# A change to a kernel

A Trainium2 kernel in raw Bass. Each change is traced through the code before it is run; then its result is given, and at the end why.

## The inputs

The reference program's inputs, by name, type and shape:

~~~text
L0_attn_hidden: float32 [4, 1024, 128]
L0_attn_Wk: float32 [32, 128]
L0_attn_Wv: float32 [32, 128]
L0_attn_Wq: float32 [32, 128]
L0_attn_Wo: float32 [128, 32]
L0_attn_ckw: float32 [32, 4]
L0_attn_ckb: float32 [32]
L0_attn_cvw: float32 [32, 4]
L0_attn_cvb: float32 [32]
L0_attn_cqw: float32 [32, 4]
L0_attn_cqb: float32 [32]
L0_attn_mW1: float32 [32, 32]
L0_attn_mW2: float32 [32, 32]
L0_attn_aW: float32 [32, 128]
L0_attn_ab: float32 [32]
L0_attn_eW: float32 [32, 128]
L0_attn_eb: float32 [32]
L0_attn_tW: float32 [32, 128]
L0_attn_tb: float32 [32]
L0_attn_norm_g: float32 [128]
L0_attn_gW: float32 [128, 128]
L0_attn_gb: float32 [128]
L0_ffn_Wqkv: float32 [6, 128, 3072]
L0_ffn_q_scale: float32 [6, 64]
L0_ffn_k_scale: float32 [6, 64]
L0_ffn_Wo: float32 [6, 1024, 128]
L0_ffn_ln_g: float32 [6, 128]
L0_ffn_ln_b: float32 [6, 128]
L0_ffn_W1: float32 [6, 128, 682]
L0_ffn_b1: float32 [6, 682]
L0_ffn_W2: float32 [6, 341, 128]
L0_ffn_b2: float32 [6, 128]
~~~

## The kernel

This version passes the check below. Parts that the changes do not touch are left out, as marked.

~~~python
from contextlib import ExitStack
import numpy as np
import concourse.bass as bass
from concourse import mybir
ALU = mybir.AluOpType
ACT = mybir.ActivationFunctionType
AX = mybir.AxisListType
F32 = mybir.dt.float32
BF16 = mybir.dt.bfloat16
P = 128
LN_EXP = "natural_log_exp_and_others"
SIGMOID = "sigmoid_and_others"
# ... lines 13 to 17 left out
    DH = q_scale.shape[1]
# ... lines 19 to 21 left out
    B = 4
    WIN = P // B
    NW = x_mid.shape[1] // DIM
    S = NW * WIN
# ... lines 26 to 32 left out
        def sb(name, shape, dt=F32):
            return ctx.enter_context(nc.sbuf_tensor(name, shape, dt))
# ... lines 35 to 47 left out
        ident = sb("ident", [P, P])
# ... lines 49 to 70 left out
    (XS, MS, w1, b1c, b2c, qks, ident, ones, spreadb, maskb, R0, R2, b6) = (e[k] for k in (
        "XS", "MS", "w1", "b1c", "b2c", "qks", "ident", "ones", "spreadb", "maskb", "R0", "R2", "b6"))
    DIM, DH, HALF, NW, HC, LAYERS, PAIRS, WIN, B = (e[k] for k in ("DIM", "DH", "HALF", "NW", "HC", "LAYERS", "PAIRS", "WIN", "B"))
# ... lines 74 to 77 left out
        def sb(name, shape, dt=F32):
            return ctx.enter_context(nc.sbuf_tensor(name, shape, dt))
        def sem(name):
            return nc.alloc_semaphore(name)
        X = sb("X0", [P, NW * DIM])
# ... lines 83 to 88 left out
        t_mm = sem("t_mm"); t_lo = sem("t_lo"); t_up = sem("t_up")
        loads(nc, e, dict(X=X, lng=lng, lnb=lnb, b1r=b1r, maskf=maskf, x_in=x_in, s_in=s_in, w1_in=w1_in, m_in=m_in))
        layer_norm(nc, dict(DIM=DIM, NW=NW, x_ready=None), X, None, "mid")
        block = ctx.enter_context(nc.Block())
        banks = [R0[:, 0:512], R0[:, 512:1024], R2[:, 0:512], R2[:, 512:1024]]
# ... lines 94 to 150 left out
    tab, wqkv, wo, w1, w2, b2c, qks, ident, center = (e[k] for k in (
        "tab", "wqkv", "wo", "w1", "w2", "b2c", "qks", "ident", "center"))
    DIM, DH, HALF, LAYERS = (e[k] for k in ("DIM", "DH", "HALF", "LAYERS"))
    X, lng, lnb, b1r, maskf, x_in, s_in, w1_in, m_in = (d[k] for k in (
        "X", "lng", "lnb", "b1r", "maskf", "x_in", "s_in", "w1_in", "m_in"))
# ... lines 156 to 188 left out
        def sb(name, shape, dt=F32):
            return ctx.enter_context(nc.sbuf_tensor(name, shape, dt))
# ... lines 191 to 238 left out
            def link(ins):
                steps[0] += 1
                ins.then_inc(v, 1)
                dve.wait_ge(v, steps[0])
# ... lines 243 to 279 left out
    XS, ident, R0, R2 = (e[k] for k in ("XS", "ident", "R0", "R2"))
# ... lines 281 to 284 left out
        X = ctx.enter_context(nc.sbuf_tensor("X", [P, NW * DIM], F32))
        x_tile = ctx.enter_context(nc.sbuf_tensor("x_tile", [P, 2, P], F32))
        gathered = nc.alloc_semaphore("f_gathered")
        t_mm = nc.alloc_semaphore("f_mm")
        t_ev = nc.alloc_semaphore("f_ev")
        banks = [R0[:, 0:512], R0[:, 512:1024], R2[:, 0:512], R2[:, 512:1024]]
# ... lines 291 to 313 left out
def stream(nc, e):
    (XS, MS, tab, wqkv, wo, w1, w1_now, w2, b1c, b2c, qks, ident, center, ones, spreadb, mask_now, maskb, R0, R2, R4, b6, b7) = (e[k] for k in (
        "XS", "MS", "tab", "wqkv", "wo", "w1", "w1_now", "w2", "b1c", "b2c", "qks", "ident", "center", "ones", "spreadb", "mask_now", "maskb",
        "R0", "R2", "R4", "b6", "b7"))
    DIM, DH, HALF, NW, HC, LAYERS, PAIRS, WIN, HEADS, INNER, TILES, B = (e[k] for k in (
        "DIM", "DH", "HALF", "NW", "HC", "LAYERS", "PAIRS", "WIN", "HEADS", "INNER", "TILES", "B"))
# ... lines 320 to 324 left out
    with ExitStack() as ctx:
        def sb(name, shape, dt=F32):
            return ctx.enter_context(nc.sbuf_tensor(name, shape, dt))
# ... lines 328 to 377 left out
        banks = lambda t: t.rearrange("p (r c k) -> p r c k", r=2, c=PAIRS)
# ... lines 379 to 392 left out
        def here(t, loop):
            return loop or 0 <= t < TILES
        def wait(eng, name, t, loop):
            if loop or t >= 0:
                eng.wait_ge(s[name], t + 1)
# ... lines 398 to 600 left out
        def _(dve):
# ... lines 602 to 623 left out
            def body(n, par, l=None):
# ... lines 625 to 654 left out
                if here(n - 4, l):
# ... lines 656 to 658 left out
                    for c in range(HC):
                        ins = dve.scalar_tensor_tensor(out=activated[:, c, :], in0=b7[:, c * P:(c + 1) * P],
# ... lines 661 to 757 left out
def memory(nc, hidden, proj, cols, mW1T, mW2T, mW2, WoT, gWT, norm_g, gb, mean_in, ident_in, x_mid):
    B, WIN = 4, P // 4
    DIM = gWT.shape[0]
    D = mW1T.shape[0]
    NW = hidden.shape[1] // DIM
    S = NW * WIN
    C = 64
    NC = S // C
    with ExitStack() as ctx:
        def sb(name, shape, dt=F32):
            return ctx.enter_context(nc.sbuf_tensor(name, shape, dt))
        Y = sb("Y", [P, NW * DIM])
        hT = sb("hT", [P, NW, P])
        big = sb("big", [P, 9, S])
# ... lines 772 to 777 stand in the diff
        banks = [first[:, :]] + [p[:, h:h + 512] for p in pairs for h in (0, 512)] + [final[:, :]]
        e = dict(locals())
        e.update(x_ready=None, out=x_mid)
        load_and_norm(nc, e)
        gates(nc, e)
        read = chunks(nc, ctx, e)
        e["RT"] = read
        output(nc, e)
        layer_norm(nc, dict(DIM=DIM, NW=NW, out=x_mid), Y, hidden, "memory")
def load_and_norm(nc, e):
    with ExitStack() as ctx:
        x_in = nc.alloc_semaphore("y_in")
        block = ctx.enter_context(nc.Block())
        @block.sync
        def _(sp):
            sp.dma_start(e["Y"][:, :], e["hidden"]).then_inc(x_in, 16)
# ... lines 794 to 803 stand in the diff
            return ctx.enter_context(nc.sbuf_tensor(name, shape, dt))
        def sem(name):
            return nc.alloc_semaphore(name)
        pw = sb("pw", [P, 6, D])
        cl = sb("cl", [P, 18])
        mean = sb("mean", [P, P])
        sel = sb("sel", [P, B, C])
        PAD = 3
        cin = sb("cin", [P, 3, PAD + S])
        cacc = sb("cacc", [P, 2, S])
        sg = sb("sg", [P, 3, S])
        gm = sb("gm", [P, 3, S])
        inj = sb("inj", [P, 2, S])
        aM = sb("aM", [P, B // 2, S])
        eM = sb("eM", [P, B // 2, S])
        ab = sb("ab", [P, 512])
# ... lines 820 to 826 stand in the diff
        cw = lambda i, j: cl[:, 5 * i + j:5 * i + j + 1]
        @block.sync
        def _(sp):
            sp.dma_start(pw[:, :, :], e["proj"]).then_inc(s["w_in"], 16)
            sp.dma_start(cl[:, :], e["cols"]).then_inc(s["w_in"], 16)
            sp.dma_start(mean[:, :], e["mean_in"]).then_inc(s["w_in"], 16)
        @block.gpsimd
        def _(pool):
# ... lines 835 to 838 left out
            pool.memset(cin[:, :, 0:PAD], 0.0).then_inc(s["pad"], 1)
            pool.memset(inj[:, :, :], 0.0).then_inc(s["pad"], 1)
            for h in range(2):
                t = slice(h * C, (h + 1) * C)
                if h:
                    pool.wait_ge(s["pad"], B + 3)
                pool.tensor_copy(MT[t, :, :].rearrange("p g (c t) -> p (g c) t", t=C),
                                 ident[t, t].unsqueeze(1).to_broadcast([C, B // 2 * NC, C])).then_inc(s["pad"], 1)
# ... lines 847 to 852 stand in the diff
                if g >= 2:
                    pe.wait_ge(s["t_ev"], g - 1)
                for j in range(4):
                    w = 4 * g + j
                    mm = pe.transpose(banks[g % 2][:, j * P:(j + 1) * P], Y[:, w * DIM:(w + 1) * DIM], ident[:, :])
                mm.then_inc(s["t_mm"], 1)
            pe.wait_ge(s["w_in"], 48)
            pe.wait_ge(s["t_ev"], NW // 4)
# ... lines 861 to 880 left out
            for i in range(2):
                for g in range(B // 2):
                    for h in range(H2):
                        pe.wait_ge(s["m_ev"], n - 2)
                        for half in range(2):
                            mm = pe.matmul(banks[5 + n % 3][half * C:(half + 1) * C, :], sel[:, 2 * half + g, :],
# ... lines 887 to 892 stand in the diff
            act.wait_ge(s["w_in"], 48)
            n = 0
            for i in ORDER:
                if i == 5:
                    act.preload_act_table_set(LN_EXP)
                for h in range(H2):
                    src = banks[2 + n % 3][:, :]
# ... lines 900 to 920 left out
            for i in range(3):
                for h in range(H2):
                    act.wait_ge(s["m_mm"], n + 1)
                    act.activation(gm[:, i, 512 * h:512 * h + 512], banks[5 + n % 3][:, :], ACT.Identity,
                                   bias=offset[:, i:i + 1], scale=factor[i]).then_inc(s["m_ev"], 1)
                    n += 1
            for i, dst in ((0, aM), (1, eM)):
                for g in range(B // 2):
                    for h in range(H2):
                        act.wait_ge(s["m_mm"], n + 1)
# ... lines 931 to 936 stand in the diff
            def link(ins):
                steps[0] += 1
                ins.then_inc(s["v"], 1)
                dve.wait_ge(s["v"], steps[0])
            for g in range(NW // 4):
                dve.wait_ge(s["t_mm"], g + 1)
                dve.tensor_copy(hT[:, 4 * g:4 * (g + 1), :].rearrange("p w n -> p (w n)"), banks[g % 2][:, :]).then_inc(s["t_ev"], 1)
            for h in range(H2):
                hs = slice(512 * h, 512 * h + 512)
                dve.wait_ge(s["ex"], 2 * h + 2)
                dve.scalar_tensor_tensor(out=sg[:, 2, hs], in0=sg[:, 2, hs], scalar=0.0, in1=ex[:, :],
                                         op0=ALU.max, op1=ALU.add).then_inc(s["sp"], 1)
            dve.wait_ge(s["p_ev"], 6 * H2)
            dve.wait_ge(s["pad"], B + 1)
# ... lines 951 to 960 stand in the diff
            for i in range(2):
                link(dve.tensor_copy(starts(inj[:, i, :]), starts(gm[:, i, :])))
                link(dve.memset(starts(gm[:, i, :]), 0.0))
            link(dve.memset(starts(aM[:, :, :].rearrange("p b t -> p (b t)")), 0.0))
            link(dve.memset(starts(eM[:, :, :].rearrange("p b t -> p (b t)")), 0.0))
# ... lines 966 to 975 stand in the diff
def release(nc, semaphores):
# ... lines 977 to 1006 stand in the diff
        error_q = sb("error_q", [P, 2, GD])
# ... lines 1008 to 1020 stand in the diff
        block = ctx.enter_context(nc.Block())
        by_g = lambda t: t.rearrange("p (g d) -> p g d", g=G2)
        rows = lambda b: slice(b * D, (b + 1) * D)
        half = lambda b: slice((b // 2) * C, (b // 2 + 1) * C)
        of = lambda b: slice((b % 2) * D, (b % 2 + 1) * D)
        FEATURE, QUERY = banks[0], banks[7]
# ... lines 1027 to 1032 stand in the diff
            body(0, 0)
            body(1, 1)
            with eng.Fori(2, TAIL - 1, 2) as c:
                body(c, 0, True)
                body(c + 1, 1, True)
            for c in range(TAIL, NC + 1):
                body(c, c % 2)
        def wait(eng, name, c, loop=True):
            if loop or c >= 0:
                eng.wait_ge(s[name], c + 1)
        def settled(eng):
            eng.wait_ge(s["momentum_cleared"], 1)
        def here(c, loop):
            return loop or 0 <= c < NC
        def cols(c):
            return bass.ds(c * C, C)
        def last(c):
            return bass.ds(c * C + (C - 1), 1)
        @block.gpsimd
        def _(pool):
            TT = pool.tensor_tensor
# ... lines 1054 to 1091 stand in the diff
            pe.wait_ge(s["momentum_cleared"], 1)
# ... lines 1093 to 1135 stand in the diff
                        mm = pe.matmul(FEATURE[rows(b), C:2 * C], state[rows(b), par, W2T, 0, :], hidden_t[rows(b), par, :],
                                       start=True, stop=True)
                    mm.then_inc(s["prediction_t_made"], 1)
                    settled(pe)
                    wait(pe, "hidden_ready", c)
                    for b in range(B):
                        mm = pe.matmul(at(TOK, b, D, D), hidden_t[rows(b), par, :], state[rows(b), par, W2T, 0, :],
# ... lines 1143 to 1199 stand in the diff
            for m, src in ((0, e["mW1T"]), (1, e["mW2T"]), (2, e["mW2"])):
                for b in range(B):
# ... lines 1202 to 1318 stand in the diff
def output(nc, e):
    Y, hT, banks, RT = e["Y"], e["hT"], e["banks"], e["RT"]
    B, WIN, DIM, D, NW, S = (e[k] for k in ("B", "WIN", "DIM", "D", "NW", "S"))
    G = 4
    GROUPS = NW // G
    N = G * DIM
    with ExitStack() as ctx:
        def sb(name, shape, dt=F32):
            return ctx.enter_context(nc.sbuf_tensor(name, shape, dt))
        def sem(name):
            return nc.alloc_semaphore(name)
# ... lines 1330 to 1409 left out
def shape_constants(tokens, window, head_dim, batches):
    half = np.arange(0, head_dim, 2, dtype=np.float32)
# ... lines 1412 to 1414 left out
    base = ((half + 0.4 * head_dim) / (1.4 * head_dim)).astype(np.float32)
    power = ((t - tokens // 2) / (window // 2)).astype(np.float32)
    scale = (base[None, :] ** power[:, None]).astype(np.float32)
    inv = np.float32(1.0) / scale
# ... lines 1419 to 1432 left out
    layers, dim, width = W1.shape
# ... lines 1434 to 1449 left out
    hidden = attn("hidden")
# ... lines 1451 to 1454 left out
        hidden=hidden.reshape(batches, windows, window, dim).transpose(0, 2, 1, 3).reshape(P, windows * dim),
        proj=np.stack([attn(n).T for n in ("Wk", "Wv", "Wq", "aW", "eW", "tW")], 1),
        cols=np.tile(np.concatenate([np.concatenate([attn(w), attn(b)[:, None]], 1)
                                     for w, b in (("ckw", "ckb"), ("cvw", "cvb"), ("cqw", "cqb"))]
                                    + [attn(n)[:, None] for n in ("ab", "eb", "tb")], 1), (batches, 1)),
# ... lines 1460 to 1476 left out
~~~

## The check

Each version is built for the chip and then run in the instruction-level simulator with its race detector on. The run must end, and the outputs must be finite and agree with the reference within bounds. A version can fail by a data race, a semaphore race, a deadlock, NaN or inf, wrong values, a read of memory that it has not written, or a refusal by the build. The simulator fills memory that was never written with NaN and refuses most reads of bytes that still belong to an earlier tile.

## Change 1, to the kernel above

~~~diff
--- before.py
+++ after.py
@@ -772,6 +772,10 @@
         ident = sb("m_ident", [P, P])
         MT = sb("MT", [P, B // 2, S])
         E = sb("E", [P, B // 2, S])
+        values_by_token = sb("values_by_token", [P, S])
+        rate = sb("rate", [P, NC, B // 2])
+        keys_norm = sb("keys_norm", [P, NC, B // 2])
+        last_mix = sb("last_mix", [P, NC, B // 2, 2])
         first = ctx.enter_context(nc.psum_tensor("bank0", [P, 512], F32))
         pairs = [ctx.enter_context(nc.psum_tensor(f"pair{i}", [P, 1024], F32)) for i in range(3)]
         final = ctx.enter_context(nc.psum_tensor("bank7", [P, 512], F32))
@@ -794,10 +798,13 @@
             sp.dma_start(e["ident"][:, :], e["ident_in"]).then_inc(x_in, 16)
             sp.wait_ge(x_in, 32)
     layer_norm(nc, dict(DIM=e["DIM"], NW=e["NW"], x_ready=None), e["Y"], None, "start")
-V_, TH, K_, Q_, AQ, BQ, A_, B_, EB = range(9)
+V_, K_, Q_, AQ, BQ, KT, A_, B_, EB = range(9)
 def gates(nc, e):
-    Y, hT, big, ident, MT, E, banks = (e[k] for k in ("Y", "hT", "big", "ident", "MT", "E", "banks"))
+    Y, hT, big, ident, MT, E, banks, pairs = (e[k] for k in ("Y", "hT", "big", "ident", "MT", "E", "banks", "pairs"))
+    values_by_token, rate, keys_norm, last_mix = (e[k] for k in ("values_by_token", "rate", "keys_norm", "last_mix"))
     B, WIN, DIM, D, NW, S, C, NC = (e[k] for k in ("B", "WIN", "DIM", "D", "NW", "S", "C", "NC"))
+    G2 = B // 2
+    GD = G2 * D
     H2 = S // 512
     with ExitStack() as ctx:
         def sb(name, shape, dt=F32):
@@ -820,7 +827,7 @@
         ex = sb("ex", [P, 512])
         offset = sb("offset", [P, 3])
         s = {n: sem("g_" + n) for n in (
-            "w_in pad t_mm t_ev p_mm p_ev m_mm m_ev v abs ex sp conv".split())}
+            "w_in pad t_mm t_ev p_mm p_ev m_mm m_ev v abs ex sp conv mixed k_by_token v_by_token rates_by_token keys_squared rate_ready".split())}
         block = ctx.enter_context(nc.Block())
         ORDER = (3, 4, 5, 0, 1, 2)
         factor, added = (-0.1, 0.9, -0.1), (1.0, 0.05, 0.0)
@@ -847,6 +854,11 @@
             pool.wait_ge(s["pad"], B + 4)
             for i in range(3):
                 pool.memset(offset[:, i:i + 1], added[i]).then_inc(s["pad"], 1)
+            pool.wait_ge(s["rate_ready"], 1)
+            ends = lambda t: t[:, :, :].rearrange("p g (c t) -> p c g t", t=C)[:, :, :, C - 1]
+            for k, mix in ((1, E), (0, MT)):
+                pool.wait_ge(s["mixed"], 2 - k)
+                pool.tensor_tensor(last_mix[:, :, :, k], rate[:, :, :], ends(mix), ALU.mult)
         @block.tensor
         def _(pe):
             for g in range(NW // 4):
@@ -887,6 +899,20 @@
                                            sg[:, i, 512 * h:512 * h + 512], start=True, stop=True)
                         mm.then_inc(s["m_mm"], 1)
                         n += 1
+            def by_token(dst, src, columns, width):
+                for c in range(NC):
+                    for h in range(2):
+                        t = slice(h * C, (h + 1) * C)
+                        mm = pe.matmul(dst[t, c * width:(c + 1) * width], src[t, c * C:(c + 1) * C], ident[t, t][:, columns],
+                                       start=True, stop=True)
+                return mm
+            pe.wait_ge(s["p_ev"], 6 * H2)
+            pe.wait_ge(s["conv"], 1)
+            by_token(pairs[0], big[:, K_, :], slice(0, GD), GD).then_inc(s["k_by_token"], 1)
+            pe.wait_ge(s["conv"], 2)
+            by_token(pairs[1], big[:, V_, :], slice(0, GD), GD).then_inc(s["v_by_token"], 1)
+            pe.wait_ge(s["m_ev"], 3 * H2)
+            by_token(banks[0], gm[:, 2, :], slice(0, GD, D), G2).then_inc(s["rates_by_token"], 1)
         @block.scalar
         def _(act):
             act.preload_act_table_set(SIGMOID)
@@ -931,6 +957,13 @@
                         act.activation(dst[:, g, 512 * h:512 * h + 512], banks[5 + n % 3][:, :], ACT.Identity,
                                        bias=offset[:, i:i + 1], scale=factor[i]).then_inc(s["m_ev"], 1)
                         n += 1
+            act.wait_ge(s["k_by_token"], 1)
+            act.activation(sg[:, 0, :], pairs[0][:, :], ACT.Square).then_inc(s["keys_squared"], 1)
+            act.activation(big[:, KT, :], pairs[0][:, :], ACT.Copy)
+            act.wait_ge(s["rates_by_token"], 1)
+            act.activation(rate[:, :, :].rearrange("p c g -> p (c g)"), banks[0][:, 0:NC * G2], ACT.Copy).then_inc(s["rate_ready"], 1)
+            act.wait_ge(s["v_by_token"], 1)
+            act.activation(values_by_token[:, :], pairs[1][:, :], ACT.Copy)
         @block.vector
         def _(dve):
             steps = [0]
@@ -951,10 +984,12 @@
             link(dve.tensor_scalar(cl[:, 5:10], cl[:, 5:10], 0.2, None, ALU.mult))
             for i, item in ((0, K_), (1, V_), (2, Q_)):
                 link(dve.tensor_scalar(cacc[:, 0, :], cin[:, i, 0:S], cw(i, 0), cw(i, 4), ALU.mult, ALU.add))
-                for j in (1, 2, 3):
-                    dst = big[:, item, :] if j == 3 else cacc[:, j % 2, :]
-                    link(dve.scalar_tensor_tensor(out=dst, in0=cin[:, i, j:j + S], scalar=cw(i, j),
+                for j in (1, 2):
+                    link(dve.scalar_tensor_tensor(out=cacc[:, j % 2, :], in0=cin[:, i, j:j + S], scalar=cw(i, j),
                                                   in1=cacc[:, (j + 1) % 2, :], op0=ALU.mult, op1=ALU.add))
+                dve.scalar_tensor_tensor(out=big[:, item, :], in0=cin[:, i, 3:3 + S], scalar=cw(i, 3),
+                                         in1=cacc[:, 0, :], op0=ALU.mult, op1=ALU.add).then_inc(s["conv"], 1)
+                dve.wait_ge(s["conv"], i + 1)
             dve.wait_ge(s["m_ev"], H2 * (3 + B))
             dve.wait_ge(s["pad"], B + 4)
             starts = lambda t: t.rearrange("p (c t) -> p c t", t=C)[:, :, 0:1]
@@ -966,10 +1001,12 @@
             link(dve.tensor_tensor_scan(big[:, A_, :], gm[:, 0, :], inj[:, 0, :], 0.0, ALU.mult, ALU.add))
             link(dve.tensor_tensor_scan(big[:, EB, :], gm[:, 1, :], inj[:, 1, :], 0.0, ALU.mult, ALU.add))
             link(dve.tensor_tensor_scan(big[:, B_, :], gm[:, 0, :], big[:, EB, :], 0.0, ALU.mult, ALU.add))
-            link(dve.tensor_copy(big[:, TH, :], gm[:, 2, :]))
             fl = lambda t: t.rearrange("p b t -> p (b t)")
-            link(dve.tensor_tensor_scan(fl(E[:, :, :]), fl(eM[:, :, :]), fl(MT[:, :, :]), 0.0, ALU.mult, ALU.add))
-            link(dve.tensor_tensor_scan(fl(MT[:, :, :]), fl(aM[:, :, :]), fl(E[:, :, :]), 0.0, ALU.mult, ALU.add))
+            dve.tensor_tensor_scan(fl(E[:, :, :]), fl(eM[:, :, :]), fl(MT[:, :, :]), 0.0, ALU.mult, ALU.add).then_inc(s["mixed"], 1)
+            dve.wait_ge(s["mixed"], 1)
+            dve.tensor_tensor_scan(fl(MT[:, :, :]), fl(aM[:, :, :]), fl(E[:, :, :]), 0.0, ALU.mult, ALU.add).then_inc(s["mixed"], 1)
+            dve.wait_ge(s["keys_squared"], 1)
+            dve.tensor_reduce(keys_norm[:, :, :].rearrange("p c g -> p (c g)"), sg[:, 0, :].rearrange("p (x d) -> p x d", d=D), AX.X, ALU.add)
             link(dve.tensor_tensor(big[:, AQ, :], big[:, Q_, :], big[:, A_, :], ALU.mult))
             link(dve.tensor_tensor(big[:, BQ, :], big[:, Q_, :], big[:, B_, :], ALU.mult))
     release(nc, s)
@@ -977,30 +1014,30 @@
     nc.clear_and_free_semaphores(list(semaphores.values()))
     nc.all_engine_barrier()
 def chunks(nc, ctx0, e):
-    big, ident, MT, E, banks, pairs = (e[k] for k in ("big", "ident", "MT", "E", "banks", "pairs"))
+    big, MT, E, banks, pairs, values_by_token, rate, keys_norm, last_mix = (e[k] for k in (
+        "big", "MT", "E", "banks", "pairs", "values_by_token", "rate", "keys_norm", "last_mix"))
     B, D, S, C, NC = (e[k] for k in ("B", "D", "S", "C", "NC"))
     RT = ctx0.enter_context(nc.sbuf_tensor("RT", [P, S], F32))
     G2 = B // 2
     GD = G2 * D
+    KEYS, QUERIES, QUERIES_A, QUERIES_B, KEYS_BY_TOKEN = range(5)
     with ExitStack() as ctx:
         def sb(name, shape, dt=F32):
             return ctx.enter_context(nc.sbuf_tensor(name, shape, dt))
-        staged = sb("staged", [P, 2, 6, C])
-        by_token = sb("by_token", [P, 2, 3, GD])
+        staged = sb("staged", [P, 2, 5, C])
         state = sb("state", [P, 2, 3, 2, D])
         base = sb("base", [P, 3, 2, D])
         momentum_in_w = sb("momentum_in_w", [P, 3, D])
         sigmoid_t = sb("sigmoid_t", [P, C])
         hidden_t = sb("hidden_t", [P, 2, C])
         error_t = sb("error_t", [P, C])
-        sigmoid, hidden, hidden_sq, hidden_sigmoid, hidden_plus_sigmoid, slope, keys_sq, error, dz, error_scratch, dz_scratch = (
-            sb(n, [P, GD]) for n in ("sigmoid", "hidden", "hidden_sq", "hidden_sigmoid", "hidden_plus_sigmoid", "slope", "keys_sq",
+        sigmoid, hidden, hidden_sq, hidden_sigmoid, hidden_plus_sigmoid, slope, error, dz, error_scratch, dz_scratch = (
+            sb(n, [P, GD]) for n in ("sigmoid", "hidden", "hidden_sq", "hidden_sigmoid", "hidden_plus_sigmoid", "slope",
                                      "error", "dz", "error_scratch", "dz_scratch"))
-        hidden_norm, error_part, dz_part, grad_sum, grad_sq, grad_log, grad_inv, weight = (
-            sb(n, [P, G2]) for n in ("hidden_norm", "error_part", "dz_part", "grad_sum", "grad_sq", "grad_log", "grad_inv", "weight"))
-        keys_norm = sb("keys_norm", [P, 2, G2])
-        last_mix = sb("last_mix", [P, 2, G2, 2])
-        weights = sb("weights", [P, G2, 2])
+        hidden_norm, error_part, dz_part, grad_sq, grad_log, grad_inv, weight = (
+            sb(n, [P, G2]) for n in ("hidden_norm", "error_part", "dz_part", "grad_sq", "grad_log", "grad_inv", "weight"))
+        dz_mix = sb("dz_mix", [P, G2, 2, D])
+        error_mix = sb("error_mix", [P, G2, 2, D])
         dz_w = sb("dz_w", [P, G2, 2, D])
         error_w = sb("error_w", [P, G2, 2, D])
         dz_q = sb("dz_q", [P, 2, GD])
@@ -1008,13 +1045,13 @@
         kq_weighted = sb("kq_weighted", [P, G2, C])
         hq_weighted = sb("hq_weighted", [P, G2, C])
         sigmoid_q, hidden_q, hidden_qa, hidden_qb = (sb(n, [P, C]) for n in ("sigmoid_q", "hidden_q", "hidden_qa", "hidden_qb"))
-        names = ("momentum_cleared state_loaded products_issued rows_staged tokens_transposed tokens_in_sbuf "
+        names = ("momentum_cleared state_loaded products_issued rows_staged "
                  "z_t_made z_made sigmoid_t_ready sigmoid_ready hidden_t_ready hidden_ready "
                  "keys_by_queries keys_by_queries_weighted prediction_t_made prediction_made error_t_ready error_ready "
-                 "dhidden_made slope_product slope_sum slope_ready hidden_squared hidden_norm_ready keys_squared keys_norm_ready "
-                 "error_part_ready dz_ready dz_part_ready grad_summed grad_clamped grad_logged grad_rnorm "
-                 "last_mix_ready weights_ready weight_ready dz_weighted error_weighted dz_for_queries error_for_queries "
-                 "momentum_part base_ready w1_update_made update_made w1_updated state_updated "
+                 "dhidden_made slope_product slope_sum slope_ready hidden_norm_ready "
+                 "error_part_ready dz_ready dz_part_ready grad_summed grad_logged grad_rnorm "
+                 "dz_mixed error_mixed weight_ready dz_weighted error_weighted dz_for_queries error_for_queries "
+                 "momentum_part momentum_base base_ready w1_update_made update_made w1_updated state_updated "
                  "query_z_made query_sigmoid query_hidden query_hidden_a query_hidden_b "
                  "hidden_by_queries hidden_by_queries_weighted read_made read_in_sbuf").split()
         s = {n: nc.alloc_semaphore("c_" + n) for n in names}
@@ -1027,6 +1064,7 @@
         TOK, DH, KQ = pairs
         both = lambda pair, o, n: pair[:, :].rearrange("p (g x) -> p g x", g=G2)[:, :, o:o + n]
         at = lambda pair, b, o, n: pair[half(b), 512 * (b % 2) + o:512 * (b % 2) + o + n]
+        READ = 512 + 2 * C
         TAIL = NC - 2
         def drive(eng, body):
             body(-1, 1)
@@ -1054,38 +1092,35 @@
             pool.memset(state[:, 0, :, 1, :], 0.0).then_inc(s["momentum_cleared"], 1)
             def body(c, par, loop=False):
                 n, R = c + 1, c - 1
-                if here(n, loop):
-                    wait(pool, "query_z_made", n - 2, loop)
-                    pool.tensor_copy(staged[:, 1 - par, :, :], big[:, V_:BQ + 1, cols(n)]).then_inc(s["rows_staged"], 1)
-                if here(R, loop):
-                    wait(pool, "query_hidden", R)
-                    wait(pool, "read_made", R - 1, loop)
-                    TT(hidden_qa[:, :], hidden_q[:, :], big[:, A_, cols(R)], ALU.mult).then_inc(s["query_hidden_a"], 1)
-                    TT(hidden_qb[:, :], hidden_q[:, :], big[:, B_, cols(R)], ALU.mult).then_inc(s["query_hidden_b"], 1)
                 if here(c, loop):
+                    wait(pool, "state_updated", c - 1, loop)
+                    TT(momentum_in_w[:, :, :], state[:, par, :, 1, :], big[:, B_, last(c)].unsqueeze(2).to_broadcast([P, 3, D]), ALU.mult).then_inc(s["momentum_part"], 1)
+                    wait(pool, "dz_ready", c - 1, loop)
                     wait(pool, "hidden_ready", c)
-                    wait(pool, "hidden_norm_ready", c - 1, loop)
-                    TT(hidden_sq[:, :], hidden[:, :], hidden[:, :], ALU.mult).then_inc(s["hidden_squared"], 1)
-                    wait(pool, "dz_ready", c - 1, loop)
                     TT(hidden_sigmoid[:, :], hidden[:, :], sigmoid[:, :], ALU.mult).then_inc(s["slope_product"], 1)
                     TT(hidden_plus_sigmoid[:, :], hidden[:, :], sigmoid[:, :], ALU.add).then_inc(s["slope_sum"], 1)
                     wait(pool, "slope_product", c)
                     wait(pool, "slope_sum", c)
                     TT(slope[:, :], hidden_plus_sigmoid[:, :], hidden_sigmoid[:, :], ALU.subtract).then_inc(s["slope_ready"], 1)
+                if here(R, loop):
+                    wait(pool, "read_made", R - 1, loop)
+                    wait(pool, "query_hidden", R)
+                    TT(hidden_qa[:, :], hidden_q[:, :], big[:, A_, cols(R)], ALU.mult).then_inc(s["query_hidden_a"], 1)
+                    TT(hidden_qb[:, :], hidden_q[:, :], big[:, B_, cols(R)], ALU.mult).then_inc(s["query_hidden_b"], 1)
+                if here(c, loop):
+                    TT(base[:, :, 1, :], state[:, par, :, 1, :], big[:, EB, last(c)].unsqueeze(2).to_broadcast([P, 3, D]), ALU.mult).then_inc(s["momentum_base"], 1)
                 if here(n, loop):
-                    wait(pool, "tokens_in_sbuf", n)
-                    wait(pool, "keys_norm_ready", n - 1, loop)
-                    TT(keys_sq[:, :], by_token[:, 1 - par, 2, :], by_token[:, 1 - par, 2, :], ALU.mult).then_inc(s["keys_squared"], 1)
-                    rate = by_g(by_token[:, 1 - par, 1, :])[:, :, 0:1]
-                    TT(last_mix[:, 1 - par, :, 0:1], rate, MT[:, :, last(n)], ALU.mult).then_inc(s["last_mix_ready"], 1)
-                    TT(last_mix[:, 1 - par, :, 1:2], rate, E[:, :, last(n)], ALU.mult).then_inc(s["last_mix_ready"], 1)
+                    wait(pool, "query_z_made", n - 2, loop)
+                    wait(pool, "w1_update_made", n - 2, loop)
+                    pool.tensor_copy(staged[:, 1 - par, :, :], big[:, K_:KT + 1, cols(n)]).then_inc(s["rows_staged"], 1)
                 if here(c, loop):
+                    wait(pool, "query_z_made", c - 2, loop)
                     wait(pool, "weight_ready", c)
-                    wait(pool, "query_z_made", c - 2, loop)
                     each = weight[:, :].unsqueeze(2).to_broadcast([P, G2, D])
                     TT(by_g(dz_q[:, par, :]), by_g(dz[:, :]), each, ALU.mult).then_inc(s["dz_for_queries"], 1)
                     wait(pool, "read_made", c - 2, loop)
                     TT(by_g(error_q[:, par, :]), by_g(error[:, :]), each, ALU.mult).then_inc(s["error_for_queries"], 1)
+            pool.wait_ge(s["momentum_cleared"], 1)
             drive(pool, body)
         @block.tensor
         def _(pe):
@@ -1093,43 +1128,33 @@
             pe.wait_ge(s["state_loaded"], 16 * 3 * B)
             W1T, W2T, W2 = range(3)
             def body(c, par, loop=False):
-                n, R, rp = c + 1, c - 1, 1 - par
+                R, rp = c - 1, 1 - par
                 if here(c, loop):
                     wait(pe, "rows_staged", c)
                     wait(pe, "w1_updated", c - 1, loop)
                     pe.sem_inc(s["products_issued"], 1)
                     for b in range(B):
-                        mm = pe.matmul(FEATURE[rows(b), 0:C], state[rows(b), par, W1T, 0, :], staged[rows(b), par, K_, :],
+                        mm = pe.matmul(FEATURE[rows(b), 0:C], state[rows(b), par, W1T, 0, :], staged[rows(b), par, KEYS, :],
                                        start=True, stop=True)
                     mm.then_inc(s["z_t_made"], 1)
                     for b in range(B):
-                        mm = pe.matmul(at(TOK, b, 0, D), staged[rows(b), par, K_, :], state[rows(b), par, W1T, 0, :],
+                        mm = pe.matmul(at(TOK, b, 0, D), staged[rows(b), par, KEYS, :], state[rows(b), par, W1T, 0, :],
                                        start=True, stop=True)
                     mm.then_inc(s["z_made"], 1)
+                if here(R, loop):
+                    settled(pe)
+                    wait(pe, "dz_for_queries", R)
+                    for b in range(B):
+                        mm = pe.matmul(QUERY[rows(b), 0:C], dz_q[half(b), rp, of(b)], kq_weighted[half(b), b % 2, :],
+                                       start=False, stop=True)
+                    mm.then_inc(s["query_z_made"], 1)
+                if here(c, loop):
                     settled(pe)
                     wait(pe, "state_updated", c - 1, loop)
                     for b in range(B):
-                        mm = pe.matmul(at(KQ, b, 0, C), staged[rows(b), par, K_, :], staged[rows(b), par, Q_, :],
+                        mm = pe.matmul(at(KQ, b, 0, C), staged[rows(b), par, KEYS, :], staged[rows(b), par, QUERIES, :],
                                        start=True, stop=True)
                     mm.then_inc(s["keys_by_queries"], 1)
-                if here(n, loop):
-                    wait(pe, "rows_staged", n)
-                    wait(pe, "tokens_in_sbuf", n - 1, loop)
-                    wait(pe, "query_hidden", R, loop)
-                    pe.sem_inc(s["products_issued"], 1)
-                    for i in range(3):
-                        for h in range(2):
-                            t = slice(h * C, (h + 1) * C)
-                            mm = pe.matmul(QUERY[t, P + i * GD:P + (i + 1) * GD], staged[t, 1 - par, i, :], ident[t, t], start=True, stop=True)
-                    mm.then_inc(s["tokens_transposed"], 1)
-                if here(R, loop):
-                    settled(pe)
-                    wait(pe, "query_hidden", R)
-                    wait(pe, "read_in_sbuf", R - 1, loop)
-                    for b in range(B):
-                        mm = pe.matmul(at(DH, b, C, C), hidden_t[rows(b), rp, :], hidden_q[rows(b), :], start=True, stop=True)
-                    mm.then_inc(s["hidden_by_queries"], 1)
-                if here(c, loop):
                     wait(pe, "hidden_t_ready", c)
                     pe.sem_inc(s["products_issued"], 1)
                     for b in range(B):
@@ -1143,57 +1168,58 @@
                                        start=True, stop=True)
                     mm.then_inc(s["prediction_made"], 1)
                     settled(pe)
+                    wait(pe, "read_in_sbuf", c - 2, loop)
                     wait(pe, "error_t_ready", c)
-                    wait(pe, "hidden_by_queries_weighted", R, loop)
                     for b in range(B):
                         mm = pe.matmul(at(DH, b, 0, D), error_t[rows(b), :], state[rows(b), par, W2, 0, :], start=True, stop=True)
                     mm.then_inc(s["dhidden_made"], 1)
-                    if here(n, loop):
-                        wait(pe, "tokens_in_sbuf", n)
+                if here(R, loop):
+                    settled(pe)
+                    if here(c, loop):
+                        wait(pe, "keys_by_queries_weighted", c)
+                    else:
+                        wait(pe, "state_updated", R)
+                    wait(pe, "query_hidden", R)
+                    for b in range(B):
+                        mm = pe.matmul(at(KQ, b, C, C), hidden_t[rows(b), rp, :], hidden_q[rows(b), :], start=True, stop=True)
+                    mm.then_inc(s["hidden_by_queries"], 1)
+                if here(c, loop):
                     pe.sem_inc(s["products_issued"], 1)
                     for b in range(B):
-                        pe.matmul(QUERY[rows(b), 0:C], state[rows(b), par, W1T, 0, :], staged[rows(b), par, AQ, :], start=True, stop=False)
-                        pe.matmul(QUERY[rows(b), 0:C], state[rows(b), par, W1T, 1, :], staged[rows(b), par, BQ, :], start=False, stop=False)
+                        pe.matmul(QUERY[rows(b), 0:C], state[rows(b), par, W1T, 0, :], staged[rows(b), par, QUERIES_A, :], start=True, stop=False)
+                        pe.matmul(QUERY[rows(b), 0:C], state[rows(b), par, W1T, 1, :], staged[rows(b), par, QUERIES_B, :], start=False, stop=False)
                 if here(R, loop):
                     if here(c, loop):
                         wait(pe, "dz_ready", c)
                     wait(pe, "query_hidden_a", R)
                     wait(pe, "query_hidden_b", R)
+                    pe.sem_inc(s["products_issued"], 1)
+                    for b in range(B):
+                        pe.matmul(DH[rows(b), READ:READ + C], state[rows(b), rp, W2T, 0, :], hidden_qa[rows(b), :], start=True, stop=False)
+                        pe.matmul(DH[rows(b), READ:READ + C], state[rows(b), rp, W2T, 1, :], hidden_qb[rows(b), :], start=False, stop=False)
+                    settled(pe)
+                    wait(pe, "error_for_queries", R)
                     wait(pe, "hidden_by_queries_weighted", R)
-                    wait(pe, "error_for_queries", R)
-                    pe.sem_inc(s["products_issued"], 1)
-                    o = 512 + 2 * C
                     for b in range(B):
-                        pe.matmul(DH[rows(b), o:o + C], state[rows(b), rp, W2T, 0, :], hidden_qa[rows(b), :], start=True, stop=False)
-                        pe.matmul(DH[rows(b), o:o + C], state[rows(b), rp, W2T, 1, :], hidden_qb[rows(b), :], start=False, stop=False)
-                    for b in range(B):
-                        mm = pe.matmul(DH[rows(b), o:o + C], error_q[half(b), rp, of(b)], hq_weighted[half(b), b % 2, :],
+                        mm = pe.matmul(DH[rows(b), READ:READ + C], error_q[half(b), rp, of(b)], hq_weighted[half(b), b % 2, :],
                                        start=False, stop=True)
                     mm.then_inc(s["read_made"], 1)
                 if here(c, loop):
                     settled(pe)
                     wait(pe, "dz_weighted", c)
                     for b in range(B):
-                        mm = pe.matmul(FEATURE[rows(b), 2 * C:2 * C + 2 * D], by_token[half(b), par, 2, of(b)],
+                        mm = pe.matmul(FEATURE[rows(b), 2 * C:2 * C + 2 * D], staged[half(b), par, KEYS_BY_TOKEN, of(b)],
                                        dz_w[half(b), b % 2, :, :].rearrange("p k d -> p (k d)"), start=True, stop=True)
                     mm.then_inc(s["w1_update_made"], 1)
                     settled(pe)
                     wait(pe, "error_weighted", c)
-                    wait(pe, "keys_by_queries_weighted", c)
-                    o = 512 + 2 * C
                     for b in range(B):
-                        pe.matmul(KQ[rows(b), o:o + 2 * D], hidden[half(b), of(b)],
+                        pe.matmul(KQ[rows(b), READ:READ + 2 * D], hidden[half(b), of(b)],
                                   error_w[half(b), b % 2, :, :].rearrange("p k d -> p (k d)"), start=True, stop=True)
                         for k in range(2):
-                            mm = pe.matmul(KQ[rows(b), o + (2 + k) * D:o + (3 + k) * D], error_w[half(b), b % 2, k, :],
+                            mm = pe.matmul(KQ[rows(b), READ + (2 + k) * D:READ + (3 + k) * D], error_w[half(b), b % 2, k, :],
                                            hidden[half(b), of(b)], start=True, stop=True)
                     mm.then_inc(s["update_made"], 1)
-                    settled(pe)
-                    wait(pe, "dz_for_queries", c)
-                    for b in range(B):
-                        mm = pe.matmul(QUERY[rows(b), 0:C], dz_q[half(b), par, of(b)], kq_weighted[half(b), b % 2, :],
-                                       start=False, stop=True)
-                    mm.then_inc(s["query_z_made"], 1)
             drive(pe, body)
         @block.scalar
         def _(act):
@@ -1202,117 +1228,115 @@
                     act.dma_start(state[rows(b), 0, m, 0, :], src).then_inc(s["state_loaded"], 16)
             act.preload_act_table_set(SIGMOID)
             def body(c, par, loop=False):
-                n, R = c + 1, c - 1
+                R = c - 1
                 if here(c, loop):
                     wait(act, "z_t_made", c)
                     act.activation(sigmoid_t[:, :], FEATURE[:, 0:C], ACT.Sigmoid).then_inc(s["sigmoid_t_ready"], 1)
+                    wait(act, "slope_ready", c - 1, loop)
                     wait(act, "z_made", c)
-                    wait(act, "slope_ready", c - 1, loop)
                     act.activation(by_g(sigmoid[:, :]), both(TOK, 0, D), ACT.Sigmoid).then_inc(s["sigmoid_ready"], 1)
-                if here(n, loop):
-                    wait(act, "tokens_transposed", n)
-                    wait(act, "update_made", n - 2, loop)
-                    act.activation(by_token[:, 1 - par, :, :].rearrange("p i x -> p (i x)"), QUERY[:, P:P + 3 * GD], ACT.Copy).then_inc(s["tokens_in_sbuf"], 1)
+                if here(R, loop):
+                    wait(act, "query_z_made", R)
+                    act.activation(sigmoid_q[:, :], QUERY[:, 0:C], ACT.Sigmoid).then_inc(s["query_sigmoid"], 1)
                 if here(c, loop):
+                    wait(act, "error_part_ready", c - 1, loop)
+                    wait(act, "hidden_ready", c)
+                    for g in range(G2):
+                        d = slice(g * D, (g + 1) * D)
+                        ins = act.activation(hidden_sq[:, d], hidden[:, d], ACT.Square, accum_out=hidden_norm[:, g:g + 1])
+                    ins.then_inc(s["hidden_norm_ready"], 1)
                     act.preload_act_table_set(LN_EXP)
-                    wait(act, "grad_clamped", c)
+                    wait(act, "grad_summed", c)
                     act.activation(grad_log[:, :], grad_sq[:, :], ACT.Ln).then_inc(s["grad_logged"], 1)
+                    wait(act, "weight_ready", c - 1, loop)
                     wait(act, "grad_logged", c)
-                    wait(act, "weight_ready", c - 1, loop)
                     act.activation(grad_inv[:, :], grad_log[:, :], ACT.Exp, scale=-0.5).then_inc(s["grad_rnorm"], 1)
                     act.preload_act_table_set(SIGMOID)
                 if here(R, loop):
                     wait(act, "read_made", R)
-                    act.activation(RT[:, cols(R)], DH[:, 512 + 2 * C:512 + 3 * C], ACT.Copy).then_inc(s["read_in_sbuf"], 1)
-                if here(c, loop):
-                    wait(act, "query_z_made", c)
-                    act.activation(sigmoid_q[:, :], QUERY[:, 0:C], ACT.Sigmoid).then_inc(s["query_sigmoid"], 1)
+                    act.activation(RT[:, cols(R)], DH[:, READ:READ + C], ACT.Copy).then_inc(s["read_in_sbuf"], 1)
             drive(act, body)
         @block.vector
         def _(dve):
             TT = dve.tensor_tensor
             STT = dve.scalar_tensor_tensor
             def body(c, par, loop=False):
-                n, R = c + 1, c - 1
+                R = c - 1
                 if here(c, loop):
+                    wait(dve, "hidden_by_queries", c - 2, loop)
                     wait(dve, "sigmoid_t_ready", c)
-                    wait(dve, "hidden_by_queries", c - 2, loop)
                     TT(hidden_t[:, par, :], FEATURE[:, 0:C], sigmoid_t[:, :], ALU.mult).then_inc(s["hidden_t_ready"], 1)
                     wait(dve, "sigmoid_ready", c)
-                    wait(dve, "hidden_squared", c - 1, loop)
                     TT(by_g(hidden[:, :]), both(TOK, 0, D), by_g(sigmoid[:, :]), ALU.mult).then_inc(s["hidden_ready"], 1)
-                if here(R, loop):
-                    wait(dve, "hidden_by_queries", R)
-                    wait(dve, "read_made", R - 1, loop)
-                    TT(hq_weighted[:, :, :], both(DH, C, C), MT[:, :, cols(R)], ALU.mult).then_inc(s["hidden_by_queries_weighted"], 1)
-                if here(c, loop):
+                    wait(dve, "query_z_made", c - 1, loop)
+                    wait(dve, "keys_by_queries", c)
+                    TT(kq_weighted[:, :, :], both(KQ, 0, C), MT[:, :, cols(c)], ALU.mult).then_inc(s["keys_by_queries_weighted"], 1)
                     wait(dve, "prediction_t_made", c)
                     STT(out=error_t[:, :], in0=FEATURE[:, C:2 * C], scalar=0.2, in1=big[:, V_, cols(c)],
                         op0=ALU.mult, op1=ALU.subtract).then_inc(s["error_t_ready"], 1)
+                if here(R, loop):
+                    wait(dve, "query_hidden_a", R - 1, loop)
+                    wait(dve, "query_hidden_b", R - 1, loop)
+                    wait(dve, "query_sigmoid", R)
+                    TT(hidden_q[:, :], QUERY[:, 0:C], sigmoid_q[:, :], ALU.mult).then_inc(s["query_hidden"], 1)
+                if here(c, loop):
+                    wait(dve, "error_for_queries", c - 1, loop)
                     wait(dve, "prediction_made", c)
-                    wait(dve, "tokens_in_sbuf", c)
-                    wait(dve, "error_for_queries", c - 1, loop)
-                    STT(out=by_g(error[:, :]), in0=both(TOK, D, D), scalar=0.2, in1=by_g(by_token[:, par, 0, :]),
+                    STT(out=by_g(error[:, :]), in0=both(TOK, D, D), scalar=0.2, in1=by_g(values_by_token[:, cols(c)]),
                         op0=ALU.mult, op1=ALU.subtract).then_inc(s["error_ready"], 1)
-                    wait(dve, "hidden_squared", c)
-                    dve.tensor_reduce(hidden_norm[:, :], by_g(hidden_sq[:, :]), AX.X, ALU.add).then_inc(s["hidden_norm_ready"], 1)
+                    wait(dve, "hidden_norm_ready", c)
                     wait(dve, "error_ready", c)
-                    wait(dve, "hidden_norm_ready", c)
                     for g in range(G2):
                         d = slice(g * D, (g + 1) * D)
                         ins = STT(out=error_scratch[:, d], in0=error[:, d], scalar=hidden_norm[:, g:g + 1], in1=error[:, d],
                                   op0=ALU.mult, op1=ALU.mult, accum_out=error_part[:, g:g + 1])
                     ins.then_inc(s["error_part_ready"], 1)
+                    wait(dve, "dz_for_queries", c - 1, loop)
+                    wait(dve, "slope_ready", c)
                     wait(dve, "dhidden_made", c)
-                    wait(dve, "slope_ready", c)
-                    wait(dve, "dz_for_queries", c - 1, loop)
                     TT(by_g(dz[:, :]), both(DH, 0, D), by_g(slope[:, :]), ALU.mult).then_inc(s["dz_ready"], 1)
                     wait(dve, "dz_ready", c)
-                    wait(dve, "keys_norm_ready", c)
                     for g in range(G2):
                         d = slice(g * D, (g + 1) * D)
-                        ins = STT(out=dz_scratch[:, d], in0=dz[:, d], scalar=keys_norm[:, par, g:g + 1], in1=dz[:, d],
+                        ins = STT(out=dz_scratch[:, d], in0=dz[:, d], scalar=keys_norm[:, c_ds(c), g], in1=dz[:, d],
                                   op0=ALU.mult, op1=ALU.mult, accum_out=dz_part[:, g:g + 1])
                     ins.then_inc(s["dz_part_ready"], 1)
                     wait(dve, "error_part_ready", c)
                     wait(dve, "dz_part_ready", c)
-                    TT(grad_sum[:, :], dz_part[:, :], error_part[:, :], ALU.add).then_inc(s["grad_summed"], 1)
-                    wait(dve, "grad_summed", c)
-                    dve.tensor_scalar(grad_sq[:, :], grad_sum[:, :], 1e-12, None, ALU.max).then_inc(s["grad_clamped"], 1)
-                    wait(dve, "keys_by_queries", c)
-                    wait(dve, "query_z_made", c - 1, loop)
-                    TT(kq_weighted[:, :, :], both(KQ, 0, C), MT[:, :, cols(c)], ALU.mult).then_inc(s["keys_by_queries_weighted"], 1)
-                    wait(dve, "state_updated", c - 1, loop)
-                    dve.tensor_scalar(momentum_in_w[:, :, :], state[:, par, :, 1, :], big[:, B_, last(c)], None, ALU.mult).then_inc(s["momentum_part"], 1)
-                    dve.tensor_scalar(base[:, :, 1, :], state[:, par, :, 1, :], big[:, EB, last(c)], None, ALU.mult)
+                    STT(out=grad_sq[:, :], in0=dz_part[:, :], scalar=1e-12, in1=error_part[:, :],
+                        op0=ALU.max, op1=ALU.add).then_inc(s["grad_summed"], 1)
+                    mix = last_mix[:, c_ds(c), :, :].rearrange("p c g k -> p (c g) k").unsqueeze(3).to_broadcast([P, G2, 2, D])
+                    TT(dz_mix[:, :, :, :], by_g(dz[:, :]).unsqueeze(2).to_broadcast([P, G2, 2, D]), mix, ALU.mult).then_inc(s["dz_mixed"], 1)
+                if here(R, loop):
+                    wait(dve, "read_made", R - 1, loop)
+                    wait(dve, "hidden_by_queries", R)
+                    TT(hq_weighted[:, :, :], both(KQ, C, C), MT[:, :, cols(R)], ALU.mult).then_inc(s["hidden_by_queries_weighted"], 1)
+                if here(c, loop):
+                    inv = grad_inv[:, :].unsqueeze(2).to_broadcast([P, G2, 2 * D])
+                    flat = lambda t: t[:, :, :, :].rearrange("p g k d -> p g (k d)")
+                    wait(dve, "dz_mixed", c)
+                    wait(dve, "grad_rnorm", c)
+                    STT(out=flat(dz_w), in0=inv, scalar=1.0, in1=flat(dz_mix),
+                        op0=ALU.min, op1=ALU.mult).then_inc(s["dz_weighted"], 1)
+                    TT(error_mix[:, :, :, :], by_g(error[:, :]).unsqueeze(2).to_broadcast([P, G2, 2, D]), mix, ALU.mult).then_inc(s["error_mixed"], 1)
+                    wait(dve, "error_mixed", c)
+                    STT(out=flat(error_w), in0=inv, scalar=1.0, in1=flat(error_mix),
+                        op0=ALU.min, op1=ALU.mult).then_inc(s["error_weighted"], 1)
                     wait(dve, "momentum_part", c)
+                    wait(dve, "momentum_base", c)
                     STT(out=base[:, :, 0, :], in0=state[:, par, :, 0, :], scalar=big[:, A_, last(c)], in1=momentum_in_w[:, :, :],
                         op0=ALU.mult, op1=ALU.add).then_inc(s["base_ready"], 1)
-                    wait(dve, "grad_rnorm", c)
-                    wait(dve, "last_mix_ready", 2 * c + 1)
-                    STT(out=weights[:, :, :], in0=grad_inv[:, :].unsqueeze(2).to_broadcast([P, G2, 2]), scalar=1.0,
-                        in1=last_mix[:, par, :, :], op0=ALU.min, op1=ALU.mult).then_inc(s["weights_ready"], 1)
-                    wait(dve, "weights_ready", c)
-                    each = weights[:, :, :].unsqueeze(3).to_broadcast([P, G2, 2, D])
-                    TT(dz_w[:, :, :, :], by_g(dz[:, :]).unsqueeze(2).to_broadcast([P, G2, 2, D]), each, ALU.mult).then_inc(s["dz_weighted"], 1)
-                    TT(error_w[:, :, :, :], by_g(error[:, :]).unsqueeze(2).to_broadcast([P, G2, 2, D]), each, ALU.mult).then_inc(s["error_weighted"], 1)
-                    STT(out=weight[:, :], in0=grad_inv[:, :], scalar=1.0, in1=by_g(by_token[:, par, 1, :])[:, :, 0],
-                        op0=ALU.min, op1=ALU.mult).then_inc(s["weight_ready"], 1)
-                if here(n, loop):
-                    wait(dve, "keys_squared", n)
-                    dve.tensor_reduce(keys_norm[:, 1 - par, :], by_g(keys_sq[:, :]), AX.X, ALU.add).then_inc(s["keys_norm_ready"], 1)
-                if here(c, loop):
+                    wait(dve, "base_ready", c)
                     wait(dve, "w1_update_made", c)
-                    wait(dve, "base_ready", c)
                     TT(state[:, 1 - par, 0, :, :], base[:, 0, :, :], FEATURE[:, 2 * C:2 * C + 2 * D].rearrange("p (k d) -> p k d", k=2),
                        ALU.add).then_inc(s["w1_updated"], 1)
+                    STT(out=weight[:, :], in0=grad_inv[:, :], scalar=1.0, in1=rate[:, c_ds(c), :].rearrange("p c g -> p (c g)"),
+                        op0=ALU.min, op1=ALU.mult).then_inc(s["weight_ready"], 1)
                     wait(dve, "update_made", c)
                     TT(state[:, 1 - par, 1:3, :, :], base[:, 1:3, :, :],
-                       KQ[:, 512 + 2 * C:512 + 2 * C + 4 * D].rearrange("p (i k d) -> p i k d", i=2, k=2), ALU.add).then_inc(s["state_updated"], 1)
-                    wait(dve, "query_sigmoid", c)
-                    wait(dve, "query_hidden_a", c - 1, loop)
-                    wait(dve, "query_hidden_b", c - 1, loop)
-                    TT(hidden_q[:, :], QUERY[:, 0:C], sigmoid_q[:, :], ALU.mult).then_inc(s["query_hidden"], 1)
+                       KQ[:, READ:READ + 4 * D].rearrange("p (i k d) -> p i k d", i=2, k=2), ALU.add).then_inc(s["state_updated"], 1)
+            def c_ds(c):
+                return bass.ds(c, 1)
             drive(dve, body)
     release(nc, s)
     return RT
~~~

### Trace

1. Hunks in order.
- `memory`: adds `values_by_token`, `rate`, `keys_norm`, `last_mix`.
- `big` is renumbered: V 0, K 1, Q 2, AQ 3, BQ 4, KT 5, A 6, B 7, EB 8.
- `gates`: six semaphores are added. Pool fills `last_mix`. PE transposes K, V and the rate into `pairs[0]`, `pairs[1]`, `banks[0]`. ACT copies them out and squares K into `sg[:, 0]`. DVE reduces to `keys_norm`. `conv` and `mixed` replace some links, and the TH copy goes.
- `chunks`: `staged` has 5 rows and `by_token` goes. `dz_mix` and `error_mix` arrive. The momentum products move to Pool and the hidden norm to ACT. `hidden_by_queries` moves from DH to KQ, and the query finish moves to the next trip.

2. Shapes. The constants give D=32, G2=2, GD=64, C=64; taking S=1024 gives NC=16, H2=2. `by_token(pairs[0], ..., GD)` fills 16*64=1024 columns. Each 64-column piece stays in one bank. The rate uses identity columns 0 and 32, so 2 columns per chunk, 32 in all, which matches `banks[0][:, 0:NC * G2]`. `staged` copies `big[:, K_:KT + 1]`, items 1 to 5, matching KEYS=0 to KEYS_BY_TOKEN=4.

3. Do the gate transposes hit PSUM still being read? `pairs[0]` is banks 1 and 2. Bank 1 belongs to the hT transposes, covered by PE's `t_ev` wait of NW//4. Banks 2 to 4 belong to the projections, covered by `p_ev` 6*H2, the count DVE also uses. `banks[0]` was last evacuated under `t_ev`. The mixing work lives in banks 5 to 7. No overlap remains.

4. Is K complete when PE reads it? Taps run `cacc[0]`, j=1 to `cacc[1]`, j=2 to `cacc[0]`, and the last reads `cacc[:, 0, :]` and increments `conv`. Order K, V, Q gives conv 1 for K and 2 for V, as PE waits. DVE waits `conv` i+1 before overwriting `cacc[0]`. For the rate, `m_ev` 6 follows `gm[:, 2, :]`; DVE later clears starts only in gm rows 0 and 1.

5. Is `sg[:, 0, :]` free for ACT's Square? Its readers are the mixing matmuls, earlier on PE. The Trainium skill's TensorE page says matmuls complete in program order, so `k_by_token` covers them. Before the reduce, DVE reads only `sg[:, 2]`. `keys_squared` precedes the reduce.

6. Pool's `last_mix`: k=1 takes E after mixed 1, k=0 takes MT after mixed 2, both after `rate_ready`. `ends` yields [P, 16, 2], equal to `rate`. The old layout was index 0 for MT and 1 for E, unchanged. Could a cycle form? PE waits on conv, and DVE reaches conv without ACT's new work; ACT has issued all 14 `m_ev` increments before waiting. It drains.

7. Do the final unsignalled writes (`values_by_token`, `last_mix`, `keys_norm`) reach `chunks`? They stand last in their engines' streams. The block then closes and `release` runs `all_engine_barrier`. Whether the block exit also drains is not printed; nothing printed shows it missing. This remains a small risk.

8. Trips: bodies -1, 0, 1, loop 2 to 13, then 14, 15, 16. Body -1 stages row 0. Body 0 has no R work. In body 16 only R=15 runs. `wait` skips negative targets only with `loop` false, and the calls with c-1 or c-2 pass `loop`. In body 16 the R calls are nonnegative.

9. Pool ownership of momentum. At c=0 it waits `momentum_cleared`. At c=5 it waits for `state_updated` to reach 5, so state and base from c=4 are settled. DVE waits `momentum_part` and `momentum_base` before base and state writes, hence Pool's reads are done before trip 6's slot is overwritten.

10. `staged` slot at n=c+1 held c-1. Its last PE reader is the w1 update, after the AQ/BQ matmuls; `w1_update_made` n-2 closes that.

11. KQ, banks 5 and 6. Trip c writes [0:64] after `state_updated` c-1, DVE reads, and PE waits `keys_by_queries_weighted` before writing [64:128] of each bank. DVE reads those for hq before `error_weighted`, and only then PE writes columns 640 to 767. Region 576:640 ends where READ starts. In body 16 the else branch waits `state_updated` 15 instead. No collision.

12. DH, banks 3 and 4. dhidden waits `read_in_sbuf` c-2; READ waits `dz_ready` c. In body 16 both are absent: can READ for 15 overwrite READ 14 under ACT? PE waits `query_hidden` 15, DVE had waited `query_sigmoid` 15, and ACT issued that after the RT copy of 14, whose FIFO order the Trainium skill's PSUM page states. The copy is finished.

13. QUERY, bank 7. Trip c opens its group after `query_hidden` R. The closing matmul comes in body c+1 with `start=False`; no other write touches bank 7 between, so the written bits survive. `kq_weighted` of R is rewritten only after `query_z_made` c-1.

14. Deadlock in a middle trip c=6. PE: z 6, query 5 (`dz_for_queries` 5, Pool trip 5), KQ 6, predictions, dhidden. DVE: hidden 6, kq 6, error_t 6, hidden_q 5. ACT gives sigmoid_q 5 before the squares. Pool gives slope 6 before needing `query_hidden` 5. hq 5 comes before `error_weighted` 6, and Pool's `weight_ready` 6 comes before DVE's update wait. No edge turns back.

15. Buffer reuse. `hidden` is rewritten after `sigmoid_ready` c, which ACT issues after its square c-1 and after `slope_ready` c-1; PE's read ended with `update_made`. `error` and `weight` wait on `error_for_queries` c-1, `dz` on `dz_for_queries` c-1, `grad_inv` on `weight_ready` c-1, and `hidden_norm` on `error_part_ready` c-1. `dz_mix` and `error_mix` are covered by the earlier update waits. `hidden_t[par]` waits `hidden_by_queries` c-2.

16. Values. `max(dz_part, 1e-12) + error_part` stays positive and differs by at most 1e-12. `min(inv,1)*dz*mix` equals the old product up to rounding. `c_ds` is bound before `drive` calls body. `keys_norm[:, c_ds(c), g]` is [P,1]; merging (c g) of `last_mix` has strides 4 and 2, so it folds. Square sits among the cheap functions; its presence in both loaded sets is not printed.

17. Forecast. No certain fault was found. The riskiest access is PE's move of `hidden_by_queries` into KQ, closed by `wait(pe, "keys_by_queries_weighted", c)` and `wait(pe, "state_updated", R)`. The remaining doubt is the unsignalled tail of `gates`. The version should pass.

Verdict before the run: it passes the check (chance of passing: 77 in 100).

### Result

The version passed the check. It also gave the right result on a Trainium2 chip.

## Why change 1 passed

A near version failed with a data race:

~~~text
RaceCondition: Single-core race (core 0)
READ(state) without proper synchronization with prior op WRITE(state) which is Pool instruction #19, but this READ is only synchronized with Pool instructions through #18.
Prior Instruction I-670 :  PL Memset out=[dt.float32@state_set+32:[[384, 128], [64, 3], [1, 32]]] mode=Const constant=0  update:S[c_momentum_cleared]++1
[cut]
~~~

From that version to this one:

~~~diff
--- before.py
+++ after.py
@@ -1095,5 +1095,5 @@
                 if here(c, loop):
                     wait(pool, "state_updated", c - 1, loop)
-                    pool.tensor_scalar(momentum_in_w[:, :, :], state[:, par, :, 1, :], big[:, B_, last(c)], None, ALU.mult).then_inc(s["momentum_part"], 1)
+                    TT(momentum_in_w[:, :, :], state[:, par, :, 1, :], big[:, B_, last(c)].unsqueeze(2).to_broadcast([P, 3, D]), ALU.mult).then_inc(s["momentum_part"], 1)
                     wait(pool, "dz_ready", c - 1, loop)
                     wait(pool, "hidden_ready", c)
@@ -1109,5 +1109,5 @@
                     TT(hidden_qb[:, :], hidden_q[:, :], big[:, B_, cols(R)], ALU.mult).then_inc(s["query_hidden_b"], 1)
                 if here(c, loop):
-                    pool.tensor_scalar(base[:, :, 1, :], state[:, par, :, 1, :], big[:, EB, last(c)], None, ALU.mult).then_inc(s["momentum_base"], 1)
+                    TT(base[:, :, 1, :], state[:, par, :, 1, :], big[:, EB, last(c)].unsqueeze(2).to_broadcast([P, 3, D]), ALU.mult).then_inc(s["momentum_base"], 1)
                 if here(n, loop):
                     wait(pool, "query_z_made", n - 2, loop)
@@ -1121,4 +1121,5 @@
                     wait(pool, "read_made", c - 2, loop)
                     TT(by_g(error_q[:, par, :]), by_g(error[:, :]), each, ALU.mult).then_inc(s["error_for_queries"], 1)
+            pool.wait_ge(s["momentum_cleared"], 1)
             drive(pool, body)
         @block.tensor
~~~

The change moves the momentum product from the Vector engine to Pool. Its first read of `state` is at trip 0: `TT(momentum_in_w[:, :, :], state[:, par, :, 1, :], ...)`. Those bytes were written by Pool's own `pool.memset(state[:, 0, :, 1, :], 0.0)`. The wait ahead of the read, `wait(pool, "state_updated", c - 1, loop)`, is skipped for target -1, so it orders nothing there. What orders the pair is `pool.wait_ge(s["momentum_cleared"], 1)`, before `drive(pool, body)`. From trip 1 the `state_updated` wait covers the read.

The near version lacked that line. Its message names the memset, Pool instruction #19, and a READ(state) synchronized with Pool only through #18. The reader is not named; likely it is trip 0's `momentum_in_w` product. The near version also used `tensor_scalar` instead of `TT`. The missing wait explains a complaint about synchronization; the wait without the `TT` swap was not run.

The deciding rule comes from the message: earlier issue on Pool did not count as synchronization. The Trainium skill's GPSIMD page describes stale reads when a different core wrote the partitions. Both operands here start at partition 0, so harm on a chip is unclear, and the near version's chip result is not run. In the old kernel the Vector product sat behind `keys_by_queries`, and the Tensor engine had already waited on `momentum_cleared`.

The trace in hindsight. The forecast was right. Step 9 decided it by naming the `momentum_cleared` wait, though it neither quoted the line nor tested Pool against its own memset; step 17 named a different access as riskiest. Step 9 is false in "At c=0 it waits": the wait runs once, before `drive` and so before body -1. Step 7 is false in "They stand last in their engines' streams": the `keys_norm` reduce is followed by two linked products, AQ and BQ. Step 2's S=1024 and D=32 agree with the printed input shapes. The pass settles for the simulator the doubt about the `gates` tail, and the right chip result agrees. The right chip result also leaves no sign of trouble from Square's table set, which step 16 left open.

To carry over. When work that reads a buffer moves to the Pool queue that initialized it, check the first trip, where the loop-carried wait is skipped, for a completion wait on the initializing write.
